# A change to a kernel

A Trainium2 kernel in raw Bass. Each change is traced through the code before it is run; then its result is given, and at the end why.

## The inputs

From the reference program:

~~~python
kernel_name = 'mk_metaformer_d4_conv_nchw256_r4_b13ede'
~~~

The reference program's inputs, by name, type and shape:

~~~text
x: float32 [4, 64, 16, 16]
L0_conv_fc_w: float32 [64, 64]
L0_conv_fc_b: float32 [64]
L0_conv_dist_w: float32 [16, 64]
L0_conv_bn_gamma: float32 [64]
L0_conv_bn_beta: float32 [64]
L0_ffn_router_w: float32 [8, 64]
L0_ffn_w1: float32 [8, 682, 64]
L0_ffn_w2: float32 [8, 64, 682]
L0_ffn_w3: float32 [8, 682, 64]
L1_conv_Wq: float32 [64, 64]
L1_conv_Wk: float32 [16, 64]
L1_conv_Wv: float32 [16, 64]
L1_conv_gamma_q: float32 [64]
L1_conv_beta_q: float32 [64]
L1_conv_gamma_v: float32 [16]
L1_conv_beta_v: float32 [16]
L1_conv_pos_w: float32 [16, 1, 7, 7]
L1_conv_pos_b: float32 [16]
L1_ffn_Wr: float32 [64, 8]
L1_ffn_br: float32 [8]
L1_ffn_W1: float32 [8, 64, 128]
L1_ffn_b1: float32 [8, 128]
L1_ffn_W2: float32 [8, 128, 64]
L1_ffn_b2: float32 [8, 64]
L1_ffn_gamma: float32 [64]
L1_ffn_beta: float32 [64]
L2_conv_w_qkv: float32 [384, 64, 3, 3]
L2_conv_head_scale: float32 [8]
L2_conv_w_out: float32 [64, 128, 1, 1]
L2_conv_gamma: float32 [64]
L2_conv_beta: float32 [64]
L2_ffn_gate_w: float32 [64, 8]
L2_ffn_gate_b: float32 [8]
L2_ffn_w1: float32 [8, 64, 256]
L2_ffn_b1: float32 [8, 256]
L2_ffn_w2: float32 [8, 256, 64]
L2_ffn_b2: float32 [8, 64]
L3_conv_w_l: float32 [32, 64, 3, 3]
L3_conv_s_l: float32 [32]
L3_conv_o_l: float32 [32]
L3_conv_w_r: float32 [32, 64, 3, 3]
L3_conv_s_r: float32 [32]
L3_conv_o_r: float32 [32]
L3_conv_w_t: float32 [32, 64, 3, 3]
L3_conv_s_t: float32 [32]
L3_conv_o_t: float32 [32]
L3_conv_w_b: float32 [32, 64, 3, 3]
L3_conv_s_b: float32 [32]
L3_conv_o_b: float32 [32]
L3_conv_w2: float32 [64, 32, 3, 3]
L3_conv_s2: float32 [64]
L3_conv_o2: float32 [64]
L3_conv_w1: float32 [64, 64, 1, 1]
L3_conv_s1: float32 [64]
L3_conv_o1: float32 [64]
L3_ffn_W_gat: float32 [64, 16]
L3_ffn_att_src: float32 [4, 4]
L3_ffn_att_dst: float32 [4, 4]
L3_ffn_b_gat: float32 [16]
L3_ffn_ln_gamma: float32 [16]
L3_ffn_ln_beta: float32 [16]
L3_ffn_W1: float32 [4, 64, 128]
L3_ffn_b1: float32 [4, 128]
L3_ffn_W2: float32 [4, 128, 64]
L3_ffn_b2: float32 [4, 64]
L3_ffn_edge_index: int32 [2, 262144]
~~~

## The kernel

This version passes the check below. Parts that the changes do not touch are left out, as marked.

~~~python
from contextlib import ExitStack
import numpy as np
import concourse.bass as bass
from concourse import mybir
F32 = mybir.dt.float32
F32R = mybir.dt.float32r
F16 = mybir.dt.float16
I32 = mybir.dt.int32
ALU = mybir.AluOpType
ACT = mybir.ActivationFunctionType
AX = mybir.AxisListType
P = 128
C = 64
B, HH, WW = 4, 16, 16
N = HH * WW
T = B * N
NB = T // P
HALF = 512
BIG = 1.0e30
class Chain:
    def __init__(self, sem):
        self.sem, self.n, self.base = sem, 0, 0
    def __call__(self, eng, ins):
        ins.then_inc(self.sem, 1)
        self.n += 1
        eng.wait_ge(self.sem, self.n + self.base)
    def go_on(self, ins):
        ins.then_inc(self.sem, 1)
        self.n += 1
    def before_last(self, eng):
# ... lines 31 to 37 stand in the diff
        self.X = sb("X", [P, NB, C])
        self.Xn = sb("Xn", [P, NB, C])
        self.sq = sb("sq", [P, NB, C])
        self.moments = sb("moments", [P, NB, 8])
        self.stat = sb("stat", [P, 4, NB])
        self.XT = sb("XT", [C + 1, T])
        self.Y = sb("Y", [C, T])
        self.Y2 = sb("Y2", [P, HALF])
        self.ident = sb("ident", [P, P])
        self.PS = ctx.enter_context(nc.psum_tensor("PS", [P, 8, HALF], F32))
    def sem(self, name):
        if name not in self.sems:
            self.sems[name] = self.nc.alloc_semaphore(name)
        return self.sems[name]
    def retire(self):
        kept = ("dve_step", "act_step", "norm_", "y_", "padded_zero", "early_", "l3k_")
        done = [n for n in self.sems if not n.startswith(kept)]
        self.nc.clear_and_free_semaphores([self.sems.pop(n) for n in done])
# ... lines 56 to 58 left out
def norm_vector(v, m, eps):
    k = m.norms + 1
    do = lambda ins: m.dve_step(v, ins)
    var, dev, rdev = (m.stat[:, j, :] for j in range(1, 4))
# ... lines 63 to 69 left out
    v.tensor_scalar(var.unsqueeze(2), m.moments[:, :, 7:8], eps, None, ALU.add).then_inc(m.sem("norm_var"), 1)
    do(v.tensor_tensor(m.Xn[:], m.X[:], m.moments[:, :, 6:7].broadcast_to(full), ALU.subtract))
    v.wait_ge(m.sem("norm_dev"), k)
    do(v.reciprocal(rdev, dev))
    v.tensor_tensor(m.Xn[:], m.Xn[:], over(rdev, full), ALU.mult).then_inc(m.sem("norm_out"), 1)
    v.wait_ge(m.sem("norm_out"), k)
def norm_scalar(a, m, padded=None):
    k = m.norms + 1
    a.wait_ge(m.sem("norm_var"), k)
    a.activation(m.stat[:, 2, :], m.stat[:, 1, :], ACT.Sqrt).then_inc(m.sem("norm_dev"), 1)
    for h in range(2):
        a.wait_ge(m.sem("norm_turned"), 2 * (k - 1) + h + 1)
        a.copy(m.XT[0:C, h * HALF:(h + 1) * HALF], m.PS[0:C, h, :]).then_inc(m.sem("norm_xt"), 1)
    if padded is not None:
        a.wait_ge(m.sem("padded_zero"), m.pads + 1)
        for low in range(2):
# ... lines 86 to 91 stand in the diff
    for j in range(NB):
        last = t.transpose(m.PS[0:C, j // 4, (j % 4) * P:(j % 4 + 1) * P], m.Xn[:, j, :], m.ident[:])
        if j % 4 == 3:
            last.then_inc(m.sem("norm_turned"), 1)
    t.wait_ge(m.sem("norm_xt"), 2 * k)
def back_tensor(t, m, stacked=False):
    t.wait_ge(m.sem("y_ready"), m.backs + 1)
    if stacked:
        for j in range(NB // 2):
            last = t.transpose(m.PS[:, 7, j * P:(j + 1) * P], m.Y2[:, j * P:(j + 1) * P], m.ident[:])
    else:
        for j in range(NB):
            last = t.transpose(m.PS[:, 7, j * C:(j + 1) * C], m.Y[:, j * P:(j + 1) * P], m.ident[0:C, 0:C])
# ... lines 105 to 110 left out
def back_vector(v, m, stacked=False):
    y, view = turned_result(m, stacked)
    v.wait_ge(m.sem("y_turned"), m.backs + 1)
    m.dve_step(v, v.tensor_tensor(view(m.X), view(m.X), y, ALU.add))
def batch_stats_vector(v, m, rows, src, stats, agg, eps, gamma, beta, scale, shift, tag):
    do = lambda ins: m.dve_step(v, ins)
    for j, s in enumerate(src):
        do(v.bn_stats(stats[0:rows, j, :], s))
    do(v.bn_aggr(agg[0:rows, 0:2], stats[0:rows, 0:len(src), :]))
# ... lines 120 to 122 left out
    do(v.tensor_tensor(scale, gamma, agg[0:rows, 4:5], ALU.mult))
    do(v.tensor_tensor(agg[0:rows, 5:6], agg[0:rows, 0:1], scale, ALU.mult))
    v.tensor_tensor(shift, beta, agg[0:rows, 5:6], ALU.subtract).then_inc(m.sem(tag + "_affine"), 1)
    v.wait_ge(m.sem(tag + "_affine"), 1)
def batch_stats_scalar(a, m, rows, agg, tag):
    a.wait_ge(m.sem(tag + "_var"), 1)
    a.activation(agg[0:rows, 3:4], agg[0:rows, 2:3], ACT.Sqrt).then_inc(m.sem(tag + "_dev"), 1)
# ... lines 130 to 152 left out
def load_stage(nc, m, w):
    with ExitStack() as ctx:
# ... lines 155 to 158 left out
        def _(sp):
            sp.dma_start(m.ident[:], w["ident"]).then_inc(loaded, 16)
            sp.dma_start(xc[:].rearrange("c (b n) -> c b n", b=B), w["x"]).then_inc(loaded, 16)
            sp.dma_start(m.XT[C:C + 1, :], w["ones"]).then_inc(loaded, 16)
# ... lines 163 to 191 left out
EMB, NEAR = 16, 24
FAR2 = float(np.nextafter(np.float32(100.0), np.float32(200.0)))
DIST_ROWS = 64 + EMB
def l0_conv_stage(nc, m, w, ew):
    k = m.norms + 1
    with ExitStack() as ctx:
        sb = lambda name, shape: ctx.enter_context(nc.sbuf_tensor("l0c_" + name, shape, F32))
        dist_w, fc_w, bn = sb("dist_w", [C, EMB]), sb("fc_w", [C + 1, C]), sb("bn", [C, 2])
# ... lines 200 to 210 left out
        S = lambda name: m.sem("l0c_" + name)
# ... lines 212 to 214 left out
        def _(sp):
            sp.dma_start(dist_w[:], w["l0_dist_w"]).then_inc(S("w"), 16)
            sp.dma_start(fc_w[:], w["l0_fc_w"]).then_inc(S("w"), 16)
            sp.dma_start(bn[:], w["l0_bn"]).then_inc(S("w"), 16)
# ... lines 219 to 233 left out
        def _(a):
            norm_scalar(a, m)
            a.wait_ge(S("emb"), 1)
            for h in range(2):
# ... lines 238 to 240 left out
                a.copy(right[0:EMB, half], m.PS[0:EMB, 2 + h, :]).then_inc(S("rows"), 1)
                a.mul(left[0:EMB, half], m.PS[0:EMB, 2 + h, :], 2.0).then_inc(S("rows"), 1)
                a.activation(left[32:32 + EMB, half], m.PS[0:EMB, 2 + h, :], ACT.Square).then_inc(S("rows"), 1)
                a.activation(right[64:64 + EMB, half], m.PS[0:EMB, 2 + h, :], ACT.Square).then_inc(S("rows"), 1)
            a.wait_ge(S("lin"), 1)
            a.copy(lin[:, :, 0:C], m.PS[:, 6, :].rearrange("p (n c) -> p n c", n=NB)).then_inc(S("lin_sb"), 1)
            for b in range(B):
                a.wait_ge(S("inc_turned"), b + 1)
                a.copy(incT[:, 2 * b:2 * b + 2, :], m.PS[:, 2 + b, :].rearrange("p (a n) -> p a n", a=2)).then_inc(S("incT"), 1)
            batch_stats_scalar(a, m, C, agg, "l0c_bn")
            a.wait_ge(m.sem("l0c_bn_affine"), 1)
            for h in range(2):
                part = slice(h * HALF, (h + 1) * HALF)
                a.activation(lo[:, part], m.PS[0:C, h, :], ACT.Identity, bias=aff[:, 1:2], scale=aff[:, 0:1]).then_inc(S("act"), 1)
                a.activation(sig[:, part], m.PS[0:C, h, :], ACT.Sigmoid, bias=aff[:, 1:2], scale=aff[:, 0:1]).then_inc(S("act"), 1)
        @block.tensor
        def _(t):
# ... lines 258 to 266 left out
            for b in range(B):
                img = slice(b * N, (b + 1) * N)
                for j in range(2):
                    rows = slice(b * N + j * P, b * N + (j + 1) * P)
                    dst = m.PS[:, 2 + b, j * N:(j + 1) * N]
                    last = t.matmul(dst, left[:, rows], right[:, img], start=True, stop=True)
                last.then_inc(S("dist"), 1)
            t.transpose(m.PS[:, 7, 0:P], m.ident[:], m.ident[:]).then_inc(S("eye"), 1)
# ... lines 275 to 310 left out
        def _(v):
# ... lines 312 to 316 left out
            def nearest(b):
# ... lines 318 to 320 left out
                for r in range(NEAR // 8):
                    src = near if r == 0 else work
# ... lines 323 to 329 left out
            def incidence(b):
# ... lines 331 to 334 left out
                for j in range(2):
                    d = work[:, 2 * b + j, j * P:(j + 1) * P]
                    ins = v.tensor_tensor(d, d, m.PS[:, 7, 0:P], ALU.max)
# ... lines 338 to 351 left out
            def token_means(h):
# ... lines 353 to 356 left out
                v.tensor_tensor(part, part, m.Xn[:, 4 * h:4 * h + 4, :], ALU.add).then_inc(S("mixed"), 1)
# ... lines 358 to 382 left out
HP = -(-HID // -(-HID // P))
# ... lines 384 to 386 left out
class L0Weights:
# ... lines 388 to 398 left out
    def sem(self, name):
        return self.m.sem("early_" + name)
    def load(self, sp, w):
        S, full, tail = self.sem, HT[:-1], HT[-1]
# ... lines 403 to 418 left out
    def split(self, g):
        S = self.sem
        for e in range(E0):
# ... lines 422 to 426 left out
            w2, high, low = self.w2[0:HP, e], self.w2p[0:HP, e, :, 0:C], self.w2p[0:HP, e, :, C:2 * C]
# ... lines 428 to 430 left out
            g.tensor_tensor(low, w2, high, ALU.subtract).then_inc(S("split2"), 1)
def l0_ffn_stage(nc, m, w, ew):
    with ExitStack() as ctx:
# ... lines 434 to 443 left out
        S = lambda name: m.sem("l0f_" + name)
# ... lines 445 to 479 left out
        def _(t):
# ... lines 481 to 533 left out
            t.wait_ge(m.sem("y_ready"), m.backs + 1)
# ... lines 535 to 539 left out
        def _(a):
            norm_scalar(a, m)
            a.wait_ge(m.sem("norm_xt"), 2 * m.norms + 2)
            a.copy(xs[0:C, :], m.XT[0:C, :]).then_inc(S("xs"), 1)
            a.wait_ge(m.sem("early_rw"), 32)
            a.copy(pick[:], ew.sel[:]).then_inc(S("pick"), 1)
            softmax_scalar(a, m, prob[:, :, 0:E0], "l0f", 1)
            def high(q):
# ... lines 548 to 551 left out
                a.copy(hid_hi[0:k, q % HIDS, :], hid[0:k, q % HIDS, :]).then_inc(S("hid_hi"), 1)
            def take(e, h):
# ... lines 554 to 556 left out
                a.copy(ysb[:, e % 2, h, :], m.PS[:, h, :]).then_inc(S("ysb"), 1)
# ... lines 558 to 573 left out
        def _(v):
# ... lines 575 to 605 left out
            v.tensor_tensor(fold[:], m.ident[:, 0:C], m.ident[:, C:2 * C], ALU.add).then_inc(S("fold"), 1)
            norm_vector(v, m, 1e-5)
            v.wait_ge(S("xs"), 1)
            v.tensor_tensor(xs[C:2 * C, :], m.XT[0:C, :], xs[0:C, :], ALU.subtract).then_inc(S("xs"), 1)
# ... lines 610 to 652 left out
def l1_conv_stage(nc, m, w):
    with ExitStack() as ctx:
# ... lines 655 to 671 left out
        S = lambda name: m.sem("l1c_" + name)
# ... lines 673 to 676 left out
        def _(sp):
# ... lines 678 to 683 left out
            for dst, src in ((bn6[:, 0:2, :], "l1_bnv"), (bn6[:, 2:6, :], "l1_bnq"), (bn7[:, 0, :], "l1_bnv7")):
                sp.dma_start(dst, w[src]).then_inc(S("bn"), 16)
            for dst, src in ((pos_w, "l1_pos_w"), (pos_b, "l1_pos_b"), (pick, "l1_pick")):
                sp.dma_start(dst[:], w[src]).then_inc(S("w"), 16)
            sp.wait_ge(S("vimg"), B)
            for r in range(R1):
                sp.dma_start(vrow[r * VD:(r + 1) * VD], vimg[:, :, r:r + HH, :]).then_inc(S("vrow"), 16)
        @block.gpsimd
        def _(g):
# ... lines 693 to 698 left out
            for k, (whole, high, low) in enumerate(parts):
# ... lines 700 to 704 left out
                g.tensor_tensor(low, whole, high, ALU.subtract).then_inc(S("split"), 1)
        @block.tensor
        def _(t):
# ... lines 708 to 724 left out
            for g in range(2):
                for b in range(B):
                    dst = m.PS[:, 2 + 2 * g + b // 2, (b % 2) * N:(b % 2 + 1) * N]
# ... lines 728 to 739 left out
        def _(a):
            norm_scalar(a, m)
            a.wait_ge(m.sem("norm_xt"), 2 * m.norms + 2)
            a.copy(xs[0:C, :], m.XT[0:C, :]).then_inc(S("xs"), 1)
            def take(j):
                a.wait_ge(S("proj"), j + 1)
                a.copy(proj[:, j - 1, :].rearrange("p (k f) -> p k f", k=2), m.PS[:, bank(j):bank(j) + 2, :]).then_inc(S("taken"), 1)
            def deviations(agg, tag):
                a.wait_ge(S(tag + "_var"), 1)
                a.activation(agg[:, :, 3:4], agg[:, :, 2:3], ACT.Sqrt).then_inc(S(tag + "_dev"), 1)
# ... lines 750 to 759 left out
            a.activation(junk[0:1, 0:1], m.ident[0:1, 0:1], ACT.Identity).then_inc(S("taken"), 1)
# ... lines 761 to 765 left out
            def normalise(j):
                a.activation(proj[:, j, :], proj[:, j, :], ACT.Identity, bias=aff6[:, j, 1:2], scale=aff6[:, j, 0:1]).then_inc(S("normed"), 1)
# ... lines 768 to 783 left out
        def _(v):
# ... lines 785 to 787 left out
            v.tensor_tensor(xs[C:2 * C, :], m.XT[0:C, :], xs[0:C, :], ALU.subtract).then_inc(S("xs"), 1)
            v.wait_ge(S("bn"), 48)
            def statistics(j, agg):
# ... lines 791 to 795 left out
                for h in range(2):
                    src = proj[:, j - 1, h * HALF:(h + 1) * HALF] if j else m.PS[0:rows, bank(0) + h, :]
# ... lines 798 to 800 left out
            def affine(agg, aff, bn, tag):
# ... lines 802 to 807 left out
                v.tensor_tensor(aff[:, :, 1:2], bn[:, :, 1:2], agg[:, :, 5:6], ALU.subtract).then_inc(S(tag + "_affine"), 1)
# ... lines 809 to 840 left out
def l1_ffn_stage(nc, m, w):
    with ExitStack() as ctx:
# ... lines 843 to 861 left out
        S = lambda name: m.sem("l1f_" + name)
# ... lines 863 to 866 left out
        def _(sp):
            for k in range(2):
                sp.dma_start(raw[k * C:(k + 1) * C, :, :], w["l1_w1"]).then_inc(S("raw"), 16)
            for dst, src in ((wr, "l1_wr"), (br, "l1_br"), (b1, "l1_b1"), (w2, "l1_w2"), (b2, "l1_b2"),
                             (lnw, "l1_ln"), (pickb, "pick4"), (ones, "ones4")):
                sp.dma_start(dst[:], w[src]).then_inc(S("w"), 16)
# ... lines 873 to 923 left out
        def _(a):
# ... lines 925 to 929 left out
            a.wait_ge(m.sem("norm_xt"), 2 * m.norms + 2)
            a.copy(xs[0:C, :], m.XT[0:C, :]).then_inc(S("xs"), 1)
# ... lines 932 to 936 left out
            a.copy(gateT[:], m.PS[0:E1, 4, 0:B]).then_inc(S("gateT"), 1)
# ... lines 938 to 946 left out
            a.activation(m.stat[:, 2, :], m.stat[:, 1, :], ACT.Sqrt).then_inc(S("dev"), 1)
        @block.vector
        def _(v):
# ... lines 950 to 952 left out
            v.wait_ge(m.sem("norm_xt"), 2 * m.norms + 2)
            do(v.tensor_reduce(mean[:], m.XT[0:C, :].rearrange("c (b n) -> c b n", b=B), AX.X, ALU.add))
            v.tensor_scalar(mean[:], mean[:], 1.0 / N, None, ALU.mult).then_inc(S("mean"), 1)
            v.wait_ge(S("xs"), 1)
            v.tensor_tensor(xs[C:2 * C, :], m.XT[0:C, :], xs[0:C, :], ALU.subtract).then_inc(S("xs"), 1)
# ... lines 958 to 980 left out
            for b in range(B):
                ins = v.tensor_tensor(w2g[:, b], w2[:], over(gateW[:, b, :], [F1, E1, C]), ALU.mult)
                ins.then_inc(S("w2g"), 1) if b == B - 1 else do(ins)
            v.wait_ge(m.sem("y_turned"), m.backs + 1)
# ... lines 985 to 1000 left out
    m.norms += 1
    m.backs += 1
HEADS2, D2 = 8, 16
INNER2 = HEADS2 * D2
PADH, PADW = HH + 2, WW + 2
TAPS = [(dy, dx) for dy in range(3) for dx in range(3)]
PAIRS = [(dy, dx) for dy in (0, 2) for dx in range(3)]
QUAD = 32
def l2_conv_stage(nc, m, w):
    with ExitStack() as ctx:
        sb = lambda name, shape, dt=F32: ctx.enter_context(nc.sbuf_tensor("l2c_" + name, shape, dt))
        wqkv, wo, bn = sb("wqkv", [P, len(PAIRS), 3, P]), sb("wo", [P, 2, C]), sb("bn", [P, 2])
        hs, parity = sb("hs", [P, HEADS2]), sb("parity", [P, 2])
        same = sb("same", [P, 2, P])
        dis = sb("dis", [P, 2 * N])
        far = sb("far", [P, HEADS2, 2 * N])
        pb = sb("pb", [P, HEADS2, 2 * N])
        ones, smooth = sb("ones", [P, QUAD]), sb("smooth", [P, 1])
        rz = sb("rz", [P, 2, N])
        xp = sb("xp", [P, B, PADH, PADW])
        q, q2, k2 = sb("q", [P, T]), sb("q2", [P, T]), sb("k2", [P, T])
        kz = sb("kz", [P, 2, T])
        vc, vt = sb("vc", [P, T]), sb("vt", [P, NB, HEADS2, QUAD])
        row, sign = sb("row", [P, 4]), sb("sign", [P, 2, 2])
        root, root_hi, root_b = sb("root", [P, 2, T]), sb("root_hi", [P, 2, T], F32R), sb("root_b", [P, 2, T])
        norms = [sb("kn", [P, 2, T], F32R), sb("qn", [P, 2, T], F32R)]
        R, W = 4, 2
        den, wgt, att = sb("den", [P, R, 2, 2 * N]), sb("wgt", [P, W, 2, 2 * N]), sb("att", [P, R, 2, 2 * N])
        o = sb("o", [P, 2, T])
        stats, agg, aff = sb("stats", [P, 2, 6]), sb("agg", [P, 8]), sb("aff", [P, 2])
        S = lambda name: m.sem("l2c_" + name)
        nw = 6 + 16
        quads = [(p, b) for p in range(2) for b in range(B)]
        n = 2 * len(quads)
# ... lines 1035 to 1046 stand in the diff
                    rows = slice(QUAD * r, QUAD * (r + 1))
                    sp.dma_start(same[:, p, rows], w["head"][:, g, 0:QUAD]).then_inc(S("w"), 16)
                    sp.dma_start(wo[rows, p, :], w["l2_wo"][QUAD * (g % 4):QUAD * (g % 4 + 1), g // 4, :]).then_inc(S("w"), 16)
        @block.gpsimd
        def _(g_):
            g_.memset(xp[:], 0.0).then_inc(m.sem("padded_zero"), 1)
            g_.wait_ge(m.sem("padded_zero"), m.pads + 1)
            g_.memset(vt[:], 0.0).then_inc(S("vt_zero"), 1)
            g_.wait_ge(S("vt_zero"), 1)
            g_.wait_ge(S("far"), HEADS2)
            for u in range(n):
                g_.wait_ge(S("log"), u + 1)
# ... lines 1059 to 1067 stand in the diff
                                    start=(j == 0), stop=(j == len(PAIRS) - 1))
                last.then_inc(S("conv"), 1)
            def norm_rows(c):
                x, p = roots[c]
# ... lines 1072 to 1082 stand in the diff
                r, p = g // 2, g % 2
                for j in range(2):
# ... lines 1085 to 1107 stand in the diff
                        at = b * N + z * P
                        last = t.matmul(m.PS[:, 4 + r % 2, z * N:(z + 1) * N], norms[0][rows, p, at:at + P], norms[1][rows, p, b * N:(b + 1) * N],
                                        start=True, stop=True, tile_position=(QUAD * r, 0))
                last.then_inc(S("den"), 1)
            def scores(k):
                p, b = quads[k]
# ... lines 1114 to 1122 stand in the diff
                        at = b * N + z * P
                        last = t.matmul(m.PS[:, r, z * N:(z + 1) * N], kz[rows, p, at:at + P], q[rows, b * N:(b + 1) * N],
                                        start=True, stop=True, tile_position=(QUAD * r, 0))
                last.then_inc(S("scores"), 1)
# ... lines 1127 to 1132 stand in the diff
                    for r in range(4):
                        last = t.matmul(m.PS[QUAD * r:QUAD * (r + 1), 6 + k % 2, 0:N], vt[:, 2 * b + z, head_of(r, p), :],
# ... lines 1135 to 1146 stand in the diff
                if 2 * k + 3 < n:
                    sums(2 * k + 3)
                if k:
                    values(k - 1)
                if 2 * k + 4 < n:
                    sums(2 * k + 4)
# ... lines 1153 to 1155 left out
                t.wait_ge(S("o"), len(quads) - 2 + 2 * h)
                for p in range(2):
                    last = t.matmul(m.PS[0:C, 4 + h, :], wo[:, p, :], o[:, p, h * HALF:(h + 1) * HALF], start=(p == 0), stop=(p == 1))
                last.then_inc(S("out"), 1)
# ... lines 1160 to 1166 stand in the diff
            for g in range(HEADS2):
# ... lines 1168 to 1176 stand in the diff
                a.wait_ge(S("sums"), c + 1)
                if c >= 2:
                    a.wait_ge(S("norms"), c - 1)
# ... lines 1180 to 1189 stand in the diff
                a.wait_ge(S("den"), u + 1)
                if u >= R:
                    a.wait_ge(S("wgt"), u - R + 1)
                a.activation(den[:, u % R], m.PS[:, 4:6, :], ACT.Ln, bias=smooth[:, 0:1]).then_inc(S("log"), 1)
# ... lines 1194 to 1206 left out
            for h in range(2):
                ins = a.activation(m.Y[:, h * HALF:(h + 1) * HALF], m.PS[0:C, 4 + h, :], ACT.Relu, bias=aff[0:C, 1:2], scale=aff[0:C, 0:1])
                ins.then_inc(m.sem("y_ready"), 1) if h else m.act_step(a, ins)
        @block.vector
        def _(v):
            do = lambda ins: m.dve_step(v, ins)
            v.memset(ones[:], 1.0).then_inc(S("ones"), 1)
# ... lines 1214 to 1219 stand in the diff
            do(v.tensor_scalar(hs[:], hs[:], 0.4 - 0.003, 0.003, ALU.mult, ALU.add))
            do(v.tensor_tensor(hs[:], hs[:], hs[:], ALU.mult))
            do(v.tensor_scalar(hs[:], hs[:], -2.0, None, ALU.mult))
            do(v.reciprocal(hs[:], hs[:]))
            for g in range(HEADS2):
                v.tensor_scalar(far[:, g], dis[:], hs[:, g:g + 1], None, ALU.mult).then_inc(S("far"), 1)
            for x in range(2):
                high = (row[:, 0:2], row[:, 0:3:2])[x]
                low = (row[:, 2:4], row[:, 1:4:2])[x]
                do(v.tensor_tensor(sign[:, x, 1:2], low[:, 0:1], low[:, 1:2], ALU.add))
# ... lines 1230 to 1232 left out
            v.reciprocal(rz[:].rearrange("p z n -> p (z n)"), m.PS[:, 5, :]).then_inc(S("rz"), 1)
            def split_rows(c):
                x, p = roots[c]
                v.wait_ge(S("root"), c + 1)
                if c >= 2:
                    v.wait_ge(S("norms"), c - 1)
                do(v.tensor_scalar(root_b[:, c % 2, :], root[:, c % 2, :], sign[:, x, 1:2], None, ALU.mult))
                v.wait_ge(S("root_hi"), c + 1)
# ... lines 1241 to 1259 stand in the diff
                v.wait_ge(S("scores"), k + 1)
                if k >= 2:
                    v.wait_ge(S("values"), k - 1)
                v.tensor_tensor(att[:, u % R], wgt[:, u % W], m.PS[:, 2 * a:2 * a + 2, :], ALU.mult).then_inc(S("att"), 1)
            def result(k):
                p, b = quads[k]
                v.wait_ge(S("values"), k + 1)
                v.tensor_tensor(o[:, p, b * N:(b + 1) * N], m.PS[:, 6 + k % 2, 0:N], rz[:, p, :], ALU.mult).then_inc(S("o"), 1)
# ... lines 1268 to 1274 left out
            batch_stats_vector(v, m, C, [m.PS[0:C, 4, :], m.PS[0:C, 5, :]], stats, agg, 1e-5,
                               bn[0:C, 0:1], bn[0:C, 1:2], aff[0:C, 0:1], aff[0:C, 1:2], "l2c_bn")
            back_vector(v, m)
# ... lines 1278 to 1283 stand in the diff
def l2_ffn_stage(nc, m, w, codes):
    with ExitStack() as ctx:
        sb = lambda name, shape, dt=F32: ctx.enter_context(nc.sbuf_tensor("l2f_" + name, shape, dt))
# ... lines 1287 to 1298 left out
        S = lambda name: m.sem("l2f_" + name)
# ... lines 1300 to 1305 left out
        def _(sp):
            for r in range(2):
                sp.dma_start(raw[r * C:(r + 1) * C, :, :], w["l2_w1"]).then_inc(S("raw"), 16)
            for dst, src in ((gw, "l2_gw"), (b1, "l2_b1"), (w2, "l2_w2"), (b2, "l2_b2")):
                sp.dma_start(dst[:], w[src]).then_inc(S("w"), 16)
# ... lines 1311 to 1321 left out
        def _(t):
            norm_tensor(t, m)
            t.wait_ge(S("w"), 64)
            for j in range(NB):
                last = t.matmul(m.PS[:, 0, j * E2:(j + 1) * E2], m.XT[:, j * P:(j + 1) * P], gw[:], start=True, stop=True)
# ... lines 1327 to 1369 left out
        def _(a):
            norm_scalar(a, m)
            a.wait_ge(m.sem("norm_xt"), 2 * m.norms + 2)
            a.copy(xs[0:C, :], m.XT[0:C, :]).then_inc(S("xs"), 1)
            softmax_scalar(a, m, prob[:, :, 0:E2], "l2f", 1)
            a.wait_ge(S("w"), 64)
            for q, (e, h, j) in enumerate(steps):
# ... lines 1377 to 1380 left out
                if q == 12:
                    a.wait_ge(S("oh_turned"), 1)
                    a.wait_ge(S("keptT"), 1)
                    a.copy(ohT[:].rearrange("e (k f) -> e k f", k=2), m.PS[0:E2, 0:2, :]).then_inc(S("ohT"), 1)
        @block.vector
        def _(v):
            do = lambda ins: m.dve_step(v, ins)
            norm_vector(v, m, 1e-5)
            v.wait_ge(m.sem("norm_xt"), 2 * m.norms + 2)
            v.wait_ge(S("xs"), 1)
            v.tensor_tensor(xs[C:2 * C, :], m.XT[0:C, :], xs[0:C, :], ALU.subtract).then_inc(S("xs"), 1)
# ... lines 1392 to 1451 left out
class Codes:
# ... lines 1453 to 1470 left out
    def sem(self, name):
        return self.m.sem("l3k_" + name)
# ... lines 1473 to 1476 left out
        S, do, go, edge, code, key = self.sem, lambda ins: self.m.dve_step(v, ins), self.m.dve_step.go_on, self.edge, self.code, self.key
# ... lines 1478 to 1501 left out
    def digits_vector(self, v):
        do, flat = lambda ins: self.m.dve_step(v, ins), self.ends[:].rearrange("p r g k -> p (r g k)")
# ... lines 1504 to 1511 left out
    def hist_tensor(self, t):
        t.wait_ge(self.sem("hot"), 2 * FINE)
        every = SLOTS // SHARE
        high, low = (self.hot[:, x].rearrange("p d n -> p (d n)") for x in range(2))
# ... lines 1516 to 1518 left out
    def first_vector(self, v):
        S, do, go, m = self.sem, lambda ins: self.m.dve_step(v, ins), self.m.dve_step.go_on, self.m
# ... lines 1521 to 1527 left out
        flat = self.rest[:].rearrange("p g k -> p (g k)")
# ... lines 1529 to 1545 left out
    def most_tensor(self, t):
        S, m = self.sem, self.m
# ... lines 1548 to 1552 left out
        t.transpose(m.PS[0:1, 7, 0:P], self.most[:, 0:1], m.ident[:])
        t.transpose(m.PS[0:1, 7, P:2 * P], self.most[:, 1:2], m.ident[:]).then_inc(S("most_turned"), 1)
    def rounds_vector(self, v):
        S, do, m, top, rounds = self.sem, lambda ins: self.m.dve_step(v, ins), self.m, self.top, self.rounds
# ... lines 1557 to 1564 left out
def l3_conv(nc, m, w, codes):
    with ExitStack() as ctx:
# ... lines 1567 to 1569 left out
        xp, pp = sb("xp", [P, B, PADH, PADW]), sb("pp", [P, B, PADH, PADW])
# ... lines 1571 to 1573 left out
        S = lambda name: m.sem("l3c_" + name)
        nw = 6
        block = ctx.enter_context(nc.Block())
        def order(buf, br, b0, nb):
            s = buf[MID * br:MID * (br + 1), b0 * N:(b0 + nb) * N]
            if br < 2:
                s = s.rearrange("p (b h w) -> p b h w", b=nb, h=HH)
                return s[:, :, :, ::-1] if br == 0 else s
            s = s.rearrange("p (b w h) -> p b h w", b=nb, w=WW)
            return s[:, :, ::-1, :] if br == 2 else s
        @block.sync
        def _(sp):
            for dst, src in ((w4, "l3_w4"), (w2, "l3_w2"), (w1, "l3_w1"), (so4, "l3_so4"), (so, "l3_so"), (keep, "keep")):
                sp.dma_start(dst[:], w[src]).then_inc(S("w"), 16)
        @block.gpsimd
        def _(g):
            g.memset(xp[:], 0.0).then_inc(m.sem("padded_zero"), 1)
            g.wait_ge(m.sem("padded_zero"), m.pads + 1)
            g.memset(pp[:], 0.0).then_inc(S("pp_zero"), 1)
        @block.tensor
        def _(t):
            norm_tensor(t, m)
            t.wait_ge(m.sem("norm_pad"), 2 * B * (m.pads + 1))
            t.wait_ge(S("w"), 16 * nw)
            for h in range(2):
                t.matmul(m.PS[0:C, 4 + h, :], w1[:], m.XT[0:C, h * HALF:(h + 1) * HALF], start=True, stop=True)
            for h in range(2):
                for j, (dy, dx) in enumerate(PAIRS):
                    last = t.matmul(m.PS[:, 2 + h, :], w4[:, j, :], xp[:, 2 * h:2 * h + 2, dy:dy + HH, dx:dx + WW],
# ... lines 1603 to 1606 left out
            for j, (dy, dx) in enumerate(TAPS):
                for h in range(2):
                    last = t.matmul(m.PS[0:C, h, :], w2[:, j, :], pp[:, 2 * h:2 * h + 2, dy:dy + HH, dx:dx + WW], start=(j == 0), stop=(j == 8))
            last.then_inc(S("x1"), 1)
            back_tensor(t, m)
        @block.scalar
        def _(a):
            norm_scalar(a, m, xp)
            a.wait_ge(S("w"), 16 * nw)
            for h in range(2):
                a.wait_ge(S("branch"), h + 1)
                for br in range(4):
                    r = slice(MID * br, MID * (br + 1))
                    for b in range(2):
                        a.activation(order(seq, br, 2 * h + b, 1).rearrange("p b h w -> p (b h) w"),
                                     m.PS[r, 2 + h, b * N:(b + 1) * N].rearrange("p (h w) -> p h w", h=HH),
                                     ACT.Relu, bias=so4[r, 1:2], scale=so4[r, 0:1]).then_inc(S("seq"), 1)
            for h in range(2):
                a.activation(x2[:, h * HALF:(h + 1) * HALF], m.PS[0:C, 4 + h, :], ACT.Identity, bias=so[:, 3:4], scale=so[:, 2:3]).then_inc(S("x2"), 1)
            a.wait_ge(S("x1"), 1)
            for h in range(2):
                a.activation(m.Y[:, h * HALF:(h + 1) * HALF], m.PS[0:C, h, :], ACT.Identity, bias=so[:, 1:2], scale=so[:, 0:1]).then_inc(S("x2"), 1)
        @block.vector
        def _(v):
            do = lambda ins: m.dve_step(v, ins)
            norm_vector(v, m, 1e-6)
            codes.first_vector(v)
            v.wait_ge(S("w"), 16 * nw)
            v.wait_ge(S("seq"), 16)
            do(v.tensor_tensor_scan(top[:], keep[:], seq[:], 0.0, ALU.mult, ALU.max))
            v.wait_ge(S("pp_zero"), 1)
            for br in range(4):
                r = slice(MID * br, MID * (br + 1))
                for b in range(B):
                    ins = v.tensor_copy(pp[r, b, 1:1 + HH, 1:1 + WW], order(top, br, b, 1).rearrange("p b h w -> p (b h) w"))
# ... lines 1642 to 1647 left out
    m.norms += 1
    m.backs += 1
    m.pads += 1
def l3_edges(nc, m, w, codes, count, countT, wg, vecs):
    with ExitStack() as ctx:
# ... lines 1653 to 1657 left out
        S = lambda name: m.sem("l3e_" + name)
        block = ctx.enter_context(nc.Block())
        @block.sync
        def _(sp):
            sp.dma_start(iota[:], w["iota"]).then_inc(S("w"), 16)
            for dst, src in ((wg, "l3_wg"), (vecs, "l3_vecs")):
                sp.dma_start(dst[:], w[src]).then_inc(m.sem("l3f_w"), 16)
        @block.vector
        def _(v):
# ... lines 1667 to 1669 left out
            v.tensor_copy(ident16[:], m.ident[:]).then_inc(S("const"), 1)
# ... lines 1671 to 1760 left out
        def _(a):
# ... lines 1762 to 1764 left out
            def take(s):
                a.wait_ge(S("segment"), s + 1)
                for k in range(KB):
                    for h in range(2):
                        a.copy(count[:, KB * s + k, h * HALF:(h + 1) * HALF], m.PS[:, 2 * KB * (s % AGO) + 2 * k + h, :]).then_inc(S("count"), 1)
            for s in range(SEGS):
                a.activation(away[:, 0, 0:1], ident16[:, 0:1], ACT.Abs).then_inc(S(f"away{s}"), 1)
                with a.Fori(0, R) as i:
                    a.wait_ge(S(f"draw{s}"), 6 * i + 5)
                    a.wait_ge(S(f"away{s}"), 2 * i + 1)
                    for g in range(2):
# ... lines 1776 to 1780 left out
                        a.activation(hot_t[:, 4 * g:4 * g + 4, :], away[:, 4 * g:4 * g + 4, :], ACT.Relu, bias=unit[:], scale=-1.0).then_inc(S(f"hot_t{s}"), 1)
# ... lines 1782 to 1786 left out
            for q in range(0, 2 * NB, 2):
                a.wait_ge(S("turned"), q + 1)
                a.copy(countT[:, q % NB, (q // NB) * HALF:(q // NB + 1) * HALF], m.PS[:, q % 8, :]).then_inc(S("countT_even"), 1)
# ... lines 1790 to 1806 left out
def l3_attend(nc, m, w, ctx, codes, count, countT, wg, vecs):
# ... lines 1808 to 1819 left out
    low, neg = sb("low", [P, NB, HEADS3]), sb("neg", [P, NB, HEADS3])
# ... lines 1821 to 1830 left out
    S = lambda name: m.sem("l3f_" + name)
# ... lines 1832 to 1840 left out
    def _(sp):
        sp.dma_start(ring[0:16, 0, :], w["pick16"]).then_inc(S("picks"), 16)
        sp.dma_start(ring[0:8, 1, 0:HALF], w["pick8"]).then_inc(S("picks"), 16)
        for dst, src in ((w1[:], w["l3_fw1"]), (b1[:], w["l3_fb1"]), (w2[:], w["l3_fw2"]), (b2[:], w["l3_fb2"].unsqueeze(0))):
            sp.dma_start(dst, src).then_inc(S("experts_w"), 16)
    @block.tensor
    def _(t):
# ... lines 1848 to 1863 left out
        for q, (h, e) in enumerate(steps):
            if q >= 4:
                t.wait_ge(S("gelu"), q - 3)
            t.matmul(m.PS[:, q % 4, :], w1[:, e, :], m.XT[0:C, h * HALF:(h + 1) * HALF], start=True, stop=True).then_inc(S("up"), 1)
# ... lines 1868 to 1905 left out
        last.then_inc(S("sums"), 1)
# ... lines 1907 to 1911 left out
    def _(a):
        a.wait_ge(S("picks"), 32)
        a.copy(pick16[:].rearrange("r e p -> r (e p)"), ring[0:16, 0, :]).then_inc(S("pick"), 1)
        a.copy(pick8[:].rearrange("r e p -> r (e p)"), ring[0:8, 1, 0:HALF]).then_inc(S("pick"), 1)
        a.wait_ge(S("ad_turned"), 1)
        a.copy(adT[:].rearrange("e (k f) -> e k f", k=2), m.PS[0:16, 2:4, :]).then_inc(S("adT"), 1)
        for q in range(16):
            z, h, f = q // 8, (q // 2) % 4, q % 2
            a.wait_ge(S("wide_ps"), q + 1)
            dst = srcw if z == 0 else plain
            a.copy(dst[:, h, f * HALF:(f + 1) * HALF], m.PS[:, 6 + q % 2, :]).then_inc(S("wide"), 1)
# ... lines 1923 to 1927 left out
        a.copy(adT[0:8, :].rearrange("e (k f) -> e k f", k=2), m.PS[0:8, 6:8, :]).then_inc(S("topT"), 1)
# ... lines 1929 to 1932 left out
        def exp(i, u):
            a.wait_ge(S("smaller"), RING3 * i + (u + 1))
            a.activation(buffer(u), buffer(u), ACT.Exp, scale=-1.0).then_inc(S("exp"), 1)
# ... lines 1936 to 1945 left out
        a.wait_ge(S("sums"), 1)
        for f in range(2):
            a.copy(aggT[:, f * HALF:(f + 1) * HALF], m.PS[:, f, :]).then_inc(S("aggT"), 1)
        a.wait_ge(S("var"), 1)
        a.activation(m.stat[:, 2, :], m.stat[:, 1, :], ACT.Sqrt).then_inc(S("dev"), 1)
# ... lines 1951 to 2003 left out
        def turn(i, u, last=False):
# ... lines 2005 to 2077 left out
        for low in range(2):
# ... lines 2079 to 2081 left out
def layout(i):
# ... lines 2083 to 2132 left out
    w["l2_bn"] = np.tile(np.stack([a["L2_conv_gamma"], a["L2_conv_beta"]], 1), (2, 1))
# ... lines 2134 to 2173 left out
~~~

## The check

Each version is built for the chip and then run in the instruction-level simulator with its race detector on. The run must end, and the outputs must be finite and agree with the reference within bounds. A version can fail by a data race, a semaphore race, a deadlock, NaN or inf, wrong values, a read of memory that it has not written, or a refusal by the build. The simulator fills memory that was never written with NaN and refuses most reads of bytes that still belong to an earlier tile.

## Change 1, to the kernel above

~~~diff
--- before.py
+++ after.py
@@ -31,7 +31,7 @@
         eng.wait_ge(self.sem, self.n + self.base - 1)
 class Shared:
     def __init__(self, nc, ctx):
-        self.nc, self.ctx, self.sems, self.norms, self.backs, self.pads = nc, ctx, {}, 0, 0, 0
+        self.nc, self.ctx, self.sems, self.norms, self.backs, self.pads, self.pads_split = nc, ctx, {}, 0, 0, 0, 0
         self.dve_step = Chain(self.sem("dve_step"))
         self.act_step = Chain(self.sem("act_step"))
         sb = lambda name, shape: ctx.enter_context(nc.sbuf_tensor(name, shape, F32))
@@ -86,6 +86,37 @@
             for b in range(B):
                 src = m.PS[0:C, b // 2, (b % 2) * N:(b % 2 + 1) * N].rearrange("c (h w) -> c h w", h=HH)
                 a.copy(padded[low * C:(low + 1) * C, b, 1 - low:1 - low + HH, 1:1 + WW], src).then_inc(m.sem("norm_pad"), 1)
+def image_copy(eng, m, padded, b, low):
+    src = m.PS[0:C, b // 2, (b % 2) * N:(b % 2 + 1) * N].rearrange("c (h w) -> c h w", h=HH)
+    dst = padded[low * C:(low + 1) * C, b, 1 - low:1 - low + HH, 1:1 + WW]
+    return eng.copy(dst, src) if b < 2 else eng.tensor_copy(dst, src)
+def images_scalar(a, m, padded):
+    k = m.norms + 1
+    a.wait_ge(m.sem("norm_var"), k)
+    a.activation(m.stat[:, 2, :], m.stat[:, 1, :], ACT.Sqrt).then_inc(m.sem("norm_dev"), 1)
+    a.wait_ge(m.sem("padded_zero"), m.pads + 1)
+    a.wait_ge(m.sem("norm_turned"), 2 * (k - 1) + 1)
+    for b in range(2):
+        for low in range(2):
+            image_copy(a, m, padded, b, low).then_inc(m.sem("norm_first"), 1)
+    a.copy(m.XT[0:C, 0:HALF], m.PS[0:C, 0, :]).then_inc(m.sem("norm_xt"), 1)
+def images_vector(v, m, padded):
+    k = m.norms + 1
+    v.wait_ge(m.sem("padded_zero"), m.pads + 1)
+    v.wait_ge(m.sem("norm_turned"), 2 * (k - 1) + 2)
+    for b in range(2, B):
+        for low in range(2):
+            image_copy(v, m, padded, b, low).then_inc(m.sem("norm_second"), 1)
+    v.tensor_copy(m.XT[0:C, HALF:T], m.PS[0:C, 1, :]).then_inc(m.sem("norm_xt"), 1)
+def images_tensor(t, m):
+    k = m.norms + 1
+    t.wait_ge(m.sem("norm_out"), k)
+    for j in range(NB):
+        last = t.transpose(m.PS[0:C, j // 4, (j % 4) * P:(j % 4 + 1) * P], m.Xn[:, j, :], m.ident[:])
+        if j % 4 == 3:
+            last.then_inc(m.sem("norm_turned"), 1)
+def image_wait(t, m, h):
+    t.wait_ge(m.sem("norm_second" if h else "norm_first"), B * (m.pads_split + 1))
 def norm_tensor(t, m):
     k = m.norms + 1
     t.wait_ge(m.sem("norm_out"), k)
@@ -1035,12 +1066,15 @@
         head_of = lambda r, p: 2 * r + p
         heads = lambda x, u: x[:, head_of(2 * (u % 2), quads[u // 2][0]):head_of(2 * (u % 2) + 1, quads[u // 2][0]) + 1:2, :]
         roots = [(x, p) for x in range(2) for p in range(2)]
-        root_bank = lambda c: (6, 0)[c % 2]
+        root_bank = lambda c: (6, 4)[c % 2]
         block = ctx.enter_context(nc.Block())
         @block.sync
         def _(sp):
-            for dst, src in ((hs, "l2_hs"), (dis, "dis"), (parity, "parity"), (wqkv, "l2_wqkv"), (bn, "l2_bn")):
-                sp.dma_start(dst[:], w[src]).then_inc(S("w_first" if src in ("l2_hs", "dis", "parity") else "w"), 16)
+            for z in (1, 0, 2):
+                sp.dma_start(wqkv[:, :, z, :], w["l2_wqkv"][:, :, z, :]).then_inc(S(f"w_conv{z}"), 16)
+            for dst, src in ((hs, "l2_hs"), (dis, "dis"), (parity, "parity")):
+                sp.dma_start(dst[:], w[src]).then_inc(S("w_first"), 16)
+            sp.dma_start(bn[:], w["l2_bn"]).then_inc(S("w"), 16)
             for p in range(2):
                 for r in range(4):
                     g = head_of(r, p)
@@ -1059,9 +1093,7 @@
                 g_.tensor_tensor(den[:, u % R], heads(far, u), den[:, u % R], ALU.subtract).then_inc(S("exponent"), 1)
         @block.tensor
         def _(t):
-            norm_tensor(t, m)
-            t.wait_ge(m.sem("norm_pad"), 2 * B * (m.pads + 1))
-            t.wait_ge(S("w"), 16 * (2 + 16))
+            images_tensor(t, m)
             def conv(z, h, bank):
                 for j, (dy, dx) in enumerate(PAIRS):
                     last = t.matmul(m.PS[:, bank, :], wqkv[:, j, z, :], xp[:, 2 * h:2 * h + 2, dy:dy + HH, dx:dx + WW],
@@ -1072,11 +1104,16 @@
                 t.wait_ge(S("squares"), x + 1)
                 if c >= 2:
                     t.wait_ge(S("root"), c - 1)
+                if c == 1:
+                    t.wait_ge(S("rz"), 1)
                 for h in range(2):
                     last = t.matmul(m.PS[:, root_bank(c) + h, :], same[:, p, :], (k2, q2)[x][:, h * HALF:(h + 1) * HALF], start=True, stop=True)
                 last.then_inc(S("sums"), 1)
-            conv(1, 0, 0)
-            conv(1, 1, 1)
+            for h in range(2):
+                image_wait(t, m, h)
+                t.wait_ge(S("w_conv1"), 16)
+                conv(1, h, 2 + h)
+            t.wait_ge(m.sem("norm_xt"), 2 * (m.norms + 1))
             t.wait_ge(S("pb"), HEADS2)
             t.wait_ge(S("ones"), 1)
             for g in range(HEADS2):
@@ -1085,23 +1122,25 @@
                     last = t.matmul(m.PS[QUAD * r:QUAD * (r + 1), 5, p * N:(p + 1) * N], ones[:], pb[:, g, j * N:(j + 1) * N],
                                     start=(j == 0), stop=(j == 1), tile_position=(0, QUAD * r))
             last.then_inc(S("z"), 1)
-            conv(0, 0, 2)
+            t.wait_ge(S("w"), 16 * (1 + 16))
             norm_rows(0)
-            conv(0, 1, 3)
+            t.wait_ge(S("w_conv0"), 16)
+            conv(0, 0, 0)
+            norm_rows(1)
+            conv(0, 1, 1)
+            norm_rows(2)
             t.wait_ge(S("k_done"), 2)
-            norm_rows(1)
-            conv(2, 0, 4)
-            norm_rows(2)
-            t.wait_ge(S("rz"), 1)
-            conv(2, 1, 5)
+            t.wait_ge(S("w_conv2"), 16)
+            conv(2, 0, 2)
             norm_rows(3)
+            conv(2, 1, 3)
             def sums(u):
                 p, b = quads[u // 2]
                 t.wait_ge(S("norms"), 3 + p)
                 if u:
                     t.wait_ge(S("log"), u)
                 else:
-                    t.wait_ge(S("vc"), 1)
+                    t.wait_ge(S("root"), 4)
                 for z in range(2):
                     for r in (2 * (u % 2), 2 * (u % 2) + 1):
                         rows = slice(QUAD * r, QUAD * r + 4)
@@ -1114,9 +1153,8 @@
                 if k:
                     t.wait_ge(S("att"), 2 * k)
                 else:
-                    t.wait_ge(S("vt"), 2)
+                    t.wait_ge(S("vc"), 1)
                     t.wait_ge(S("q_done"), 1)
-                    t.wait_ge(S("root"), 4)
                 for z in range(2):
                     for r in range(4):
                         rows = slice(QUAD * r, QUAD * (r + 1))
@@ -1127,6 +1165,7 @@
             def values(k):
                 p, b = quads[k]
                 t.wait_ge(S("att"), 2 * k + 2)
+                t.wait_ge(S("vt"), 2)
                 if k >= 2:
                     t.wait_ge(S("o"), k - 1)
                 for z in range(2):
@@ -1135,12 +1174,12 @@
                                         att[:, (2 * k + r // 2) % R, r % 2, z * N:(z + 1) * N],
                                         start=(z == 0), stop=(z == 1), tile_position=(0, QUAD * r))
                 last.then_inc(S("values"), 1)
+            sums(0)
             t.wait_ge(S("vc"), 1)
-            t.wait_ge(S("q_done"), 1)
             for j in range(NB):
-                last = t.transpose(m.PS[:, 2 + j // 4, (j % 4) * P:(j % 4 + 1) * P], vc[:, j * P:(j + 1) * P], m.ident[:])
+                last = t.transpose(m.PS[:, 6 + j // 4, (j % 4) * P:(j % 4 + 1) * P], vc[:, j * P:(j + 1) * P], m.ident[:])
             last.then_inc(S("v_turned"), 1)
-            for u in range(3):
+            for u in range(1, 3):
                 sums(u)
             for k in range(len(quads)):
                 scores(k)
@@ -1160,7 +1199,7 @@
             back_tensor(t, m)
         @block.scalar
         def _(a):
-            norm_scalar(a, m, xp)
+            images_scalar(a, m, xp)
             a.wait_ge(S("w_first"), 48)
             a.activation(hs[:], hs[:], ACT.Exp, scale=-1.0).then_inc(S("minus_exp"), 1)
             a.wait_ge(S("far"), HEADS2)
@@ -1168,9 +1207,9 @@
                 a.activation(pb[:, g], far[:, g], ACT.Exp).then_inc(S("pb"), 1)
             flat = lambda x: x.rearrange("p (k f) -> p k f", k=2)
             a.wait_ge(S("conv"), 2)
-            a.activation(flat(k2[:]), m.PS[:, 0:2, :], ACT.Square).then_inc(S("squares"), 1)
+            a.activation(flat(k2[:]), m.PS[:, 2:4, :], ACT.Square).then_inc(S("squares"), 1)
             for p in range(2):
-                a.activation(flat(kz[:, p, :]), m.PS[:, 0:2, :], ACT.Copy, scale=parity[:, p:p + 1]).then_inc(S("k_done"), 1)
+                a.activation(flat(kz[:, p, :]), m.PS[:, 2:4, :], ACT.Copy, scale=parity[:, p:p + 1]).then_inc(S("k_done"), 1)
             a.wait_ge(S("ones"), 2)
             def root_of(c):
                 x, p = roots[c]
@@ -1180,10 +1219,11 @@
                 a.activation(flat(root[:, c % 2, :]), m.PS[:, root_bank(c):root_bank(c) + 2, :], ACT.Sqrt, bias=smooth[:, 0:1]).then_inc(S("root"), 1)
                 a.wait_ge(S("root"), c + 1)
                 a.copy(root_hi[:, c % 2, :], root[:, c % 2, :]).then_inc(S("root_hi"), 1)
-            root_of(0)
+            for c in range(2):
+                root_of(c)
             a.wait_ge(S("conv"), 4)
-            a.activation(flat(q2[:]), m.PS[:, 2:4, :], ACT.Square).then_inc(S("squares"), 1)
-            for c in range(1, 4):
+            a.activation(flat(q2[:]), m.PS[:, 0:2, :], ACT.Square).then_inc(S("squares"), 1)
+            for c in range(2, 4):
                 root_of(c)
             a.preload_act_table_set("natural_log_exp_and_others")
             def log(u):
@@ -1214,6 +1254,7 @@
             v.memset(smooth[:], 1e-4).then_inc(S("ones"), 1)
             do(v.tensor_reduce(row[:], m.ident[:].rearrange("p (r j) -> p j r", r=4)[:, 0:4, :], AX.X, ALU.add))
             norm_vector(v, m, 1e-6)
+            images_vector(v, m, xp)
             v.wait_ge(S("minus_exp"), 1)
             do(v.tensor_scalar(hs[:], hs[:], 1.0, None, ALU.add))
             do(v.reciprocal(hs[:], hs[:]))
@@ -1241,19 +1282,19 @@
                 v.scalar_tensor_tensor(out=norms[x][:, p, :], in0=root_hi[:, c % 2, :], scalar=sign[:, x, 0:1], in1=root_b[:, c % 2, :],
                                        op0=ALU.mult, op1=ALU.add).then_inc(S("norms"), 1)
             flat = lambda x: x.rearrange("p (k f) -> p k f", k=2)
-            split_rows(0)
+            for c in range(2):
+                split_rows(c)
             v.wait_ge(S("conv"), 4)
             v.wait_ge(S("squares"), 2)
-            v.tensor_copy(flat(q[:]), m.PS[:, 2:4, :]).then_inc(S("q_done"), 1)
-            for c in range(1, 3):
+            v.tensor_copy(flat(q[:]), m.PS[:, 0:2, :]).then_inc(S("q_done"), 1)
+            for c in range(2, 4):
                 split_rows(c)
             v.wait_ge(S("conv"), 6)
-            v.tensor_copy(flat(vc[:]), m.PS[:, 4:6, :]).then_inc(S("vc"), 1)
-            split_rows(3)
+            v.tensor_copy(flat(vc[:]), m.PS[:, 2:4, :]).then_inc(S("vc"), 1)
             v.wait_ge(S("v_turned"), 1)
             v.wait_ge(S("vt_zero"), 1)
             for h in range(2):
-                v.tensor_copy(vt[:, 4 * h:4 * h + 4, :, 0:D2], m.PS[:, 2 + h, :].rearrange("p (z g d) -> p z g d", z=4, g=HEADS2)).then_inc(S("vt"), 1)
+                v.tensor_copy(vt[:, 4 * h:4 * h + 4, :, 0:D2], m.PS[:, 6 + h, :].rearrange("p (z g d) -> p z g d", z=4, g=HEADS2)).then_inc(S("vt"), 1)
             def attention(u):
                 k, a = u // 2, u % 2
                 v.wait_ge(S("wgt"), u + 1)
@@ -1278,6 +1319,7 @@
     m.norms += 1
     m.backs += 1
     m.pads += 1
+    m.pads_split += 1
 E2, F2 = 8, 256
 CAP2 = float(-(-T * 5 // (4 * E2)))
 FLT_MAX = float(np.finfo(np.float32).max)
~~~

### Trace

1. Hunks in order.
   - `Shared.__init__` adds the counter `pads_split`.
   - New helpers `image_copy`, `images_scalar`, `images_vector`, `images_tensor` and `image_wait` touch `PS` banks 0 and 1, `xp`, `XT`, `norm_first`, `norm_second` and `norm_xt`.
   - `root_bank` goes from (6, 0) to (6, 4).
   - The `wqkv` load is split by z onto `w_conv0/1/2`; `bn` stays on `w`.
   - The tensor prologue drops `norm_tensor` and the `norm_pad` wait. The k convolution goes to banks 2 and 3, q to 0 and 1, v to 2 and 3, and the transposes of `vc` to 6 and 7.
   - The waits of `norm_rows`, `sums`, `scores` and `values` are changed.
   - Scalar and vector streams follow the new banks and order.
   - `m.pads_split += 1` is added beside the kept `m.pads += 1`.

2. New image counts in the l2 stage. `images_scalar` runs b=0,1 and low=0,1, so `norm_first` gains 4. `images_vector` runs b=2,3 and `norm_second` gains 4. `image_wait` asks for `B * (m.pads_split + 1)` = 4 with `pads_split` 0, so each wait needs every increment of its own semaphore. Both engines first wait on `padded_zero`. The memset increments it once per padded stage and `m.pads` is 0 here, so the wait is for 1 and is met.

3. Could the scalar and vector copies collide in PSUM? The scalar engine reads bank 0 after `norm_turned` reaches 2(k-1)+1, and the vector engine reads bank 1 after 2(k-1)+2. Tensor transposes j=4..7 write bank 1 while bank 0 is read, so the banks are disjoint. The Trainium skill's PSUM page keeps engines apart by bank and quadrant, which this does. The PSUM reads are fp32, legal for both engines, and the writes go to SBUF. `norm_xt` gains one from each engine, and the tensor engine waits for `2 * (m.norms + 1)`, the full total, before `conv(0, 0, 0)` reuses bank 0.

4. Weights. `w_conv1`, `w_conv0` and `w_conv2` each get one DMA of 16 and are awaited at 16. `w` now gets `bn` plus 2·8 DMAs, 17·16 = 272, equal to `16 * (1 + 16)`. `same` is therefore landed before `norm_rows(0)`. Whether an omitted line still waits on `w` for `bn` is not shown.

5. Banks 4 and 5 for odd roots. The z matmuls write bank 5, and the vector reciprocal reads it and increments `rz`. `norm_rows(1)` has `t.wait_ge(S("rz"), 1)`, which protects it. Can `rz` arrive in time? The reciprocal stands before `split_rows(0)` and depends on z, which depends on `pb`, all issued earlier, so there is no cycle. `norm_rows(2)` waits for root 1 before bank 6 is reused, and `norm_rows(3)` waits for root 2 before banks 4 and 5.

6. The q path. `conv(0, ·)` fills 0 and 1, the scalar square waits for conv 4, and the vector copy to `q` waits for conv 4 and squares 2. The two readers of banks 0 and 1 are thus serial. For v, `k_done` 2 protects banks 2 and 3, since the square and both copies there are in scalar order and `squares` 1 was already awaited. `norm_rows(1)` itself waits only for `squares` 1 and `rz` 1 and is issued before `conv(0, 1, 1)`, so `root_of(1)` before conv 4 makes progress.

7. `sums(0)` waits for norms 3 and root 4, then writes banks 4 and 5 with r=0,1. Root 4 covers the read of banks 4 and 5 by c=3 and of 6 and 7 by c=2. The transposes into 6 and 7 also wait for `vc`. `scores(0)` writes banks 0..3 after `vc` 1 and `q_done` 1, covering both pairs. `values(0)` writes bank 6 after `vt` 2, by which both reads of 6 and 7 are over. A middle trip, `sums(1)`, waits for `log` 1, the reader of 4 and 5. `vt` itself waits for `v_turned`, issued after `sums(0)`, whose norms come from `split_rows(2)`, earlier on the vector queue. The printed l2 stage closes.

8. Waits that go with the removed producer. Before the change `norm_scalar(a, m, xp)` in l2 looped low=0,1 and b=0..3, adding 8 to `norm_pad`. After it, l2 adds nothing there. Who else reads `norm_pad`? `l3_conv` does:
   `t.wait_ge(m.sem("norm_pad"), 2 * B * (m.pads + 1))`.
   The l2 stage still ends with `m.pads += 1`, so with l2 built before l3, `m.pads` is 1 and the threshold is 2·4·2 = 16.

9. Who supplies those 16? `norm_scalar(a, m, xp)` in `l3_conv` adds 8. Its call is the only remaining printed one with a padded buffer; l0, l2_ffn and the printed l1 call pass none. `norm_` is in the `kept` list, so `retire` neither clears nor renumbers the semaphore, and no other line adds to it. The value stops at 8. Is `pads` perhaps meant to lag? No: `padded_zero` is still raised by both stages and relies on `m.pads + 1` = 2 in l3, which is met. Only the `norm_pad` threshold lost its other half.

10. Consequence. The l3 tensor queue stays at that wait. Its branch convolutions never issue, the scalar engine stays at `a.wait_ge(S("branch"), h + 1)`, and the vector engine at `v.wait_ge(S("seq"), 16)`. Nothing can raise `norm_pad` afterwards.

11. Weighing. No race shows in the rebanked l2 stage, and the stuck wait in `l3_conv` is met on every schedule: 8 against 16. An unseen stale wait for 288 on `w` would also hang. The forecast is a deadlock in the l3 convolution.

Verdict before the run: it deadlocks (chance of passing: 3 in 100).

### Result

The version deadlocked.

~~~text
DeadlockException: Deadlock detected!
simulate(): machine quiescent with 18 timeline(s) still parked — deadlock:
  core 0 I-5676: parked on SemWait { wait: SyncWait { sync_type: semaphore, id: 119, ant_name: Some("norm_pad"), wait_mode: sem_ge_imm, wait_value: Some(16), wait_reg: None }, receive_overhead_ns: 12 }
  core 0 I-5746: parked on SemWait { wait: SyncWait { sync_type: semaphore, id: 126, ant_name: Some("l3c_branch"), wait_mode: sem_ge_imm, wait_value: Some(1), wait_reg: None }, receive_overhead_ns: 8 }
  core 0 I-5839: parked on SemWait { wait: SyncWait { sync_type: semaphore, id: 137, ant_name: Some("l3c_seq"), wait_mode: sem_ge_imm, wait_value: Some(16), wait_reg: None }, receive_overhead_ns: 7 }
[cut]
~~~

## Trying a fix

Steps 8 and 9 already found this fault. The first line's `norm_pad` and 16 are the `l3_conv` threshold `2 * B * (m.pads + 1)` with `m.pads` 1, against 8 increments. The lines for `l3c_branch` 1 and `l3c_seq` 16 follow from it, as step 10 says.

~~~diff
--- before.py
+++ after.py
@@ -1636,5 +1636,5 @@
         def _(t):
             norm_tensor(t, m)
-            t.wait_ge(m.sem("norm_pad"), 2 * B * (m.pads + 1))
+            t.wait_ge(m.sem("norm_pad"), 2 * B * (m.pads - m.pads_split + 1))
             t.wait_ge(S("w"), 16 * nw)
             for h in range(2):
~~~

In `l3_conv` both `m.pads` and `m.pads_split` are 1, so the wait asks for 8, exactly what `norm_scalar(a, m, xp)` adds there; every copy into `xp` is still counted. `padded_zero` keeps its threshold of 2. The l2 counts stay unchanged, and the message's waits lie in l3, so l2 appears to finish. The remaining risk is a wrong value or a race hidden behind the stop. Chance of passing: 91 in 100.

The patched version passed the check.

The run confirms that 8 is all that `l3_conv` has to wait for, and it showed no second fault; the patched version was not run on a chip. The patch cures the fault: the wait still covers all eight copies into `xp` that `norm_scalar` makes there, and it gives up no part of the change. `m.pads - m.pads_split` now counts the earlier padded stages that still raise `norm_pad`.

## Why change 1 failed

The threshold of a wait on a semaphore that is never cleared must not exceed what its producers can have added by that point, and it must be high enough to cover the increments that the wait needs. `norm_` stands in `kept`, so the count carries over from stage to stage, while `m.pads` counts padded stages whichever semaphore they raise. Before the change the two agreed, because l2's own eight copies supplied the first half.

A chip would hang too: the code holds no further increment of `norm_pad`, and the Trainium skill's page on debugging hangs names an unsatisfiable semaphore wait as a cause.

The trace in hindsight. Steps 8 and 9 decided it, and step 10 named the two waits downstream. The recounts hold: 17·16 = 272 on `w`, 4 on each image semaphore in l2. The doubt in steps 4 and 11 about an unseen wait on `w` is settled: the patched version leaves those lines alone and passes. Step 9 rested on omitted lines for its claim that nothing else raises `norm_pad`; the deadlock at 16 agrees with it.

To carry over. When one stage of a kernel moves to new semaphores but a shared, never-cleared semaphore has a threshold computed from a stage counter, recount every remaining wait on it against the producers still left.
